# A change to a kernel

A Trainium2 kernel in raw Bass. Each change is traced through the code before it is run; then its result is given, and at the end why.

## The inputs

From the reference program:

~~~python
kernel_name = 'mk_seq_preln_d2_jaxref_r8_4417a1'
~~~

The reference program's inputs, by name, type and shape:

~~~text
L0_attn_x: float32 [2, 1024, 128]
L0_attn_ln1_g: float32 [2, 128]
L0_attn_ln1_b: float32 [2, 128]
L0_attn_ln2_g: float32 [2, 128]
L0_attn_ln2_b: float32 [2, 128]
L0_attn_wq: float32 [2, 128, 128]
L0_attn_bq: float32 [2, 128]
L0_attn_wk: float32 [2, 128, 128]
L0_attn_bk: float32 [2, 128]
L0_attn_wv: float32 [2, 128, 128]
L0_attn_bv: float32 [2, 128]
L0_attn_wo: float32 [2, 128, 128]
L0_attn_w1: float32 [2, 128, 512]
L0_attn_b1: float32 [2, 512]
L0_attn_w2: float32 [2, 512, 128]
L0_ffn_wqkv: float32 [2, 128, 1536]
L0_ffn_q_scale: float32 [2, 64]
L0_ffn_k_scale: float32 [2, 64]
L0_ffn_wo: float32 [2, 512, 128]
L0_ffn_ln_g: float32 [2, 128]
L0_ffn_ln_b: float32 [2, 128]
L0_ffn_w1: float32 [2, 128, 682]
L0_ffn_b1: float32 [2, 682]
L0_ffn_w2: float32 [2, 341, 128]
L0_ffn_b2: float32 [2, 128]
L1_attn_qkv_w: float32 [128, 384]
L1_attn_qkv_b: float32 [384]
L1_attn_rq_w: float32 [128, 32]
L1_attn_rq_b: float32 [32]
L1_attn_rkv_w: float32 [128, 64]
L1_attn_rkv_b: float32 [64]
L1_attn_rout_w: float32 [32, 128]
L1_attn_rout_b: float32 [128]
L1_attn_out_w: float32 [128, 128]
L1_attn_out_b: float32 [128]
L1_attn_gl_w: float32 [8, 1]
L1_attn_gr_w: float32 [8, 1]
L1_ffn_Wr: float32 [128, 64]
L1_ffn_br: float32 [64]
L1_ffn_Wup: float32 [64, 128, 32]
L1_ffn_bup: float32 [64, 32]
L1_ffn_Wgate: float32 [64, 128, 32]
L1_ffn_bgate: float32 [64, 32]
L1_ffn_Wdown: float32 [64, 32, 128]
L1_ffn_bdown: float32 [64, 128]
~~~

## The kernel

This version passes the check below. Parts that the changes do not touch are left out, as marked.

~~~python
from collections import namedtuple
from contextlib import ExitStack
import numpy as np
import concourse.bass as bass
from concourse import mybir
P = 128
T = 2048
SEQ = 1024
NB = T // SEQ
NT = T // P
TPS = SEQ // P
CH = 512
NCH = T // CH
# ... lines 14 to 20 left out
E = 64
# ... lines 22 to 25 left out
EBLK = E * EH // P
# ... lines 27 to 36 left out
def build(nc, a, out):
    ctx = ExitStack()
    with ctx, nc.allow_non_contiguous_dma(reason="biases as columns, one element per partition"):
        uses = {}
        def sb(name, shape, dt=F32, stack=ctx):
            uses[name] = uses.get(name, 0) + 1
            return stack.enter_context(nc.sbuf_tensor(name if uses[name] == 1 else f"{name}_{uses[name]}", shape, dt))
        groups = {}
        def sems(phase, names, stack=ctx):
            if (phase, stack) not in groups:
                groups[phase, stack] = [stack.enter_context(nc.semaphore(f"{phase}_{n}")) for n in names.split()]
# ... lines 48 to 62 left out
        psb = ctx.enter_context(nc.psum_tensor("psb", [P, 8, CH], F32))
        X = sb("X", [P, T])
        H = sb("H", [P, T])
        XL = sb("XL", [P, T])
        ident = sb("ident", [P, P])
# ... lines 68 to 71 left out
        centre = sb("centre", [P, P])
        centres = [sb(f"centre{i}", [P, P]) for i in range(2)]
        eps = sb("eps", [P, 1])
        eps2 = sb("eps2", [P, 1])
        bank = [psb[:, i, :] for i in range(8)]
        def cs(c):
            return slice(c * CH, (c + 1) * CH)
# ... lines 79 to 83 left out
        def layer_norm(tag, src, dst, gain=None, bias=None, loads=None, shift=False, add=None, shifted=None, then=None, squares=None, twice=None, armed=None, entry=None, split=None):
# ... lines 85 to 87 left out
            with ExitStack() as st:
# ... lines 89 to 94 left out
                def spread_again(pe, c):
# ... lines 96 to 100 left out
                    for j in range(4):
                        t = 4 * c + j
                        last = pe.transpose(again(c)[:, j * P:(j + 1) * P], rstd1[:, t:t + 1].broadcast_to([P, P]), ident[:])
# ... lines 104 to 108 left out
                with nc.Block() as block:
                    if loads is not None:
                        @block.sync
                        def _(sp):
                            sp.wait_ge(loaded, loads(sp, loaded))
                    if then is not None:
                        @block.sync
                        def _(sp):
# ... lines 117 to 119 left out
                        if then.side is not None or split is not None:
                            @block.gpsimd
                            def _(pool):
                                if split is not None:
                                    split.lower_weights(pool)
# ... lines 125 to 127 left out
                    def _(pe):
                        def deviate(c):
# ... lines 130 to 135 left out
                            else:
                                last = pe.matmul(bank[c], centre[:], src[:, cs(c)], start=True, stop=True)
# ... lines 138 to 143 left out
                        def distribute(c):
# ... lines 145 to 147 left out
                            for j in range(4):
                                t = 4 * c + j
                                last = pe.transpose(psb[:, 6 + c % 2, j * P:(j + 1) * P], rstd[:, t:t + 1].broadcast_to([P, P]), ident[:])
                            last.then_inc(spread, 1)
                        if add is not None:
                            for i in range(6):
                                pe.matmul(psb[:, 7, 0:P], centre[:], ident[:], start=True, stop=True)
# ... lines 155 to 175 left out
                        if shifted is not None:
                            for i in range(6):
                                pe.matmul(psb[:, 0, 0:P], centre[:], ident[:], start=True, stop=True)
                    @block.scalar
                    def _(act):
# ... lines 181 to 183 left out
                        if split is not None:
                            split.upper_weights(act)
# ... lines 186 to 201 left out
                        def finish(c):
                            act.wait_ge(scaled, c + 1)
                            if split is not None:
                                act.activation(split.high[:, cs(c)], dst[:, cs(c)], ACT.Identity, bias=bias).then_inc(normed, 1)
# ... lines 206 to 218 left out
                    if shifted is not None:
                        @block.gpsimd
                        def _(pool):
# ... lines 222 to 225 left out
                    def _(dve):
# ... lines 227 to 259 left out
                        def lower(c):
                            dve.wait_ge(normed, c + 1)
                            dve.scalar_tensor_tensor(out=split.rest[:, cs(c)], in0=dst[:, cs(c)], scalar=bias, in1=split.high[:, cs(c)],
                                                     op0=ALU.add, op1=ALU.subtract).then_inc(split.rested, 1)
                        scale(0)
                        invert(1)
                        if split is not None:
                            lower(0)
                        scale(1)
                        if then is not None:
                            if split is not None:
# ... lines 271 to 281 left out
        def full_attention(tag, QH, QL, KH, KL, V, scale, result, bias, loads):
# ... lines 283 to 288 left out
            with ExitStack() as st:
# ... lines 290 to 303 left out
                with nc.Block() as block:
                    @block.sync
                    def _(sp):
                        sp.wait_ge(loaded, loads(sp, loaded))
                    @block.gpsimd
                    def _(pool):
# ... lines 310 to 315 left out
                    def _(pe):
                        def scores(u):
                            n, h = units[u]
                            b = n // TPS
                            if u >= 2:
                                pe.wait_ge(exped, u - 1)
                            for i, (q, k) in enumerate(((QH, KH), (QH, KL), (QL, KH))):
                                for a2 in range(2):
                                    r = slice(64 * a2, 64 * a2 + 64)
                                    keys = slice(b * SEQ + a2 * CH, b * SEQ + (a2 + 1) * CH)
                                    last = pe.matmul(bank[2 * (u % 2) + a2], q[r, h, n * P:(n + 1) * P], k[r, h, keys], start=(i == 0), stop=(i == 2),
                                                     tile_position=(64 * a2, 0), skip_group_check=True)
                            last.then_inc(scored, 1)
                        def turn(u):
                            pe.wait_ge(scaled, u + 1)
                            for a2 in range(2):
# ... lines 332 to 335 left out
                                for j in range(4):
                                    k = 4 * a2 + j
                                    last = pe.transpose(psb[:, turn_bank(u, a2), j * P:(j + 1) * P], pr[:, u % NP, k * P:(k + 1) * P], ident[:])
# ... lines 339 to 350 left out
                        scores(0)
                        scores(1)
                        for n in range(NT):
                            if n + 1 < NT:
                                scores(2 * n + 2)
                                scores(2 * n + 3)
# ... lines 357 to 362 left out
                    def _(dve):
# ... lines 364 to 400 left out
                    def _(act):
# ... lines 402 to 421 left out
        def window_attention(tag, Q, K, V, VS, masks, prs, pt, scale, weights, dst, first):
# ... lines 423 to 428 left out
            with ExitStack() as st:
# ... lines 430 to 438 left out
                with nc.Block() as block:
                    @block.sync
                    def _(sp):
                        first.fetch(sp)
                    @block.gpsimd
                    def _(pool):
# ... lines 445 to 451 left out
                    def _(pe):
                        def scores(n):
                            b, half, j = groups[n]
                            t = first_token(n)
                            if n >= 2:
                                pe.wait_ge(exped, n - 1)
                            for odd in range(2):
                                for h in range(2):
                                    r = slice(64 * h, 64 * h + 64)
                                    pe.matmul(psb[64 * odd:64 * odd + 64, 2 * (n % 2) + h, :], identb[r, r], masks[r, half or odd, :],
                                              start=True, stop=False, tile_position=(64 * h, 64 * odd), skip_group_check=True)
                            for k in range(HW // 2):
                                for odd in range(2):
                                    for h in range(2):
                                        r = slice(64 * h, 64 * h + 64)
                                        q = t + (2 * k + odd) * 64
                                        o = P + q - 64
                                        last = pe.matmul(psb[64 * odd:64 * odd + 64, 2 * (n % 2) + h, k * P:(k + 1) * P], Q[r, j, q:q + 64],
                                                         K[r, j, o:o + P], start=False, stop=True, tile_position=(64 * h, 64 * odd),
                                                         skip_group_check=True)
                            last.then_inc(scored, 1)
                        def turn(n):
                            pe.wait_ge(scaled, n + 1)
                            for a2, kept in enumerate((kept_a, kept_v)):
                                if n:
                                    pe.wait_ge(kept, n)
                                for w in range(4):
                                    last = pe.transpose(psb[:, 4 + a2, w * P:(w + 1) * P], prs[n % NP][:, 4 * a2 + w, :], ident[:])
# ... lines 480 to 500 left out
                        first.multiply(pe, scores)
                        for n in range(NG + 1):
                            if n + 2 < NG:
                                scores(n + 2)
# ... lines 505 to 514 left out
                    def _(dve):
# ... lines 516 to 558 left out
                    def _(act):
# ... lines 560 to 574 left out
                        first.activate(act, exp)
                        for n in range(NG + 1):
                            if n + 1 < NG:
                                exp(n + 1)
                            if n:
                                keep(n - 1)
                clear(first.flags + g)
        def local_maxima(tag, Q, KM, masks, ends, first, MT):
            NG = 2 * NT
            g = scored, maxed, split, turned, moved, cleared = sems("maxima", "scored maxed split turned moved cleared")
            with ExitStack() as st:
                mx = sb(f"{tag}_mx", [P, NT, 4, 4], stack=st)
                parts = sb(f"{tag}_parts", [P, 2, 4, 8, 4], BF16, stack=st)
                rest = sb(f"{tag}_rest", [P, 2, 4, 4], stack=st)
                def sview(k):
                    return psb[:, 4 * (k % 2):4 * (k % 2) + 4, 0:2 * WIDE].rearrange("p j (u x) -> p j u x", u=2)
                def turns(k):
                    n = k // 2 - 2
                    return n if k % 2 == 0 and n >= 0 else None
                with nc.Block() as block:
                    @block.tensor
                    def _(pe):
                        def turn(n, k):
                            pe.wait_ge(split, 5 * (n + 1))
                            flat = parts[:, n % 2, :, :, :].rearrange("p j s h -> p (j s h)")
                            for c in range(4):
                                for j in range(4):
                                    r = slice(32 * c, 32 * c + 32)
                                    last = pe.matmul(psb[32 * j:32 * j + 32, 4 * (k % 2) + c, 2 * WIDE:2 * WIDE + 32], flat[r, 32 * j:32 * j + 32], identb[r, r],
                                                     start=True, stop=True, tile_position=(32 * c, 32 * j), skip_group_check=True)
                            last.then_inc(turned, 1)
                        def scores(k):
                            n, half = divmod(k, 2)
                            b, t = divmod(n, TPS)
                            for c in range(4):
                                for j in range(4):
                                    r = slice(32 * j, 32 * j + 32)
                                    o = sview(k)[32 * c:32 * c + 32, j, :, :]
                                    if t == 0:
                                        m = first[r, c, :].unsqueeze(1).broadcast_to([32, 2, WIDE])
                                    else:
                                        m = masks[r, :, :].unsqueeze(1).broadcast_to([32, 2, 2, 32])
                                        o = ends(o)
                                    pe.matmul(o, identb[r, r], m, start=True, stop=False, tile_position=(32 * j, 32 * c), skip_group_check=True)
                            for c in range(4):
                                for j in range(4):
                                    r = slice(32 * j, 32 * j + 32)
                                    x = t * P + 32 * c
                                    last = pe.matmul(sview(k)[32 * c:32 * c + 32, j, :, :], Q[r, n * P + 32 * c:n * P + 32 * c + 32],
                                                     KM[r, 2 * half:2 * half + 2, b, x:x + WIDE], start=False, stop=True,
                                                     tile_position=(32 * j, 32 * c), skip_group_check=True)
                            last.then_inc(scored, 1)
# ... lines 627 to 644 stand in the diff
                        def move(n, k):
                            dve.wait_ge(turned, n + 1)
                            dve.tensor_copy(MT[:, n // TPS, n % TPS * P:(n % TPS + 1) * P].rearrange("p (c x) -> p c x", c=4),
                                            psb[:, 4 * (k % 2):4 * (k % 2) + 4, 2 * WIDE:2 * WIDE + 32]).then_inc(moved, 1)
                        for k in range(NG):
                            n, half = divmod(k, 2)
                            dve.wait_ge(scored, k + 1)
                            dve.tensor_reduce(mx[:, n, :, 2 * half:2 * half + 2], sview(k), AX, ALU.max).then_inc(maxed, 1)
                            if turns(k) is not None:
                                move(turns(k), k)
                        for n in (NT - 2, NT - 1):
                            move(n, NG + n - (NT - 2))
                    @block.gpsimd
                    def _(pool):
                        pool.memset(parts[:], 0.0).then_inc(cleared, 1)
                        pool.wait_ge(cleared, 1)
                        for n in range(NT):
                            step = chain(pool, split, 5 * n)
                            pool.wait_ge(maxed, 2 * n + 2)
                            if n >= 2:
                                pool.wait_ge(turned, n - 1)
                            m = mx[:, n, :, :]
                            step(pool.tensor_copy(parts[:, n % 2, :, 0, :], m))
                            step(pool.tensor_tensor(rest[:, 0, :, :], m, parts[:, n % 2, :, 0, :], ALU.subtract))
                            step(pool.tensor_copy(parts[:, n % 2, :, 1, :], rest[:, 0, :, :]))
                            step(pool.tensor_tensor(rest[:, 1, :, :], rest[:, 0, :, :], parts[:, n % 2, :, 1, :], ALU.subtract))
                            step(pool.tensor_copy(parts[:, n % 2, :, 2, :], rest[:, 1, :, :]))
                clear(g)
        def local_attention(tag, K, QM, VM, MT, masks, minus, ident2, halves, scale, result, bias, acc, ahead, tail):
            NG = 2 * NT
            NP = 2
            g = scored, exped, mixed, cleared, added, parted, joined, swapped, biased, inverted, normed, pooled = sems(
                "local", "scored exped mixed cleared added parted joined swapped biased inverted normed pooled")
            with ExitStack() as st:
                pt = sb(f"{tag}_pt", [P, NP, 4, 2, BROAD], stack=st)
                sums = sb(f"{tag}_sums", [P, P], stack=st)
                mine = sb(f"{tag}_mine", [P, 2, 2, P], stack=st)
                both = sb(f"{tag}_both", [P, 2, 2, P], stack=st)
                sview = psb[:, 0:4, 0:2 * BROAD].rearrange("p j (u x) -> p j u x", u=2)
                def vview(n, c):
                    return psb[:, 4 + 2 * (n % 2) + c, 0:2 * BROAD].rearrange("p (v x) -> p v x", v=2)
                with nc.Block() as block:
                    @block.gpsimd
                    def _(pool):
                        pool.memset(acc, 0.0).then_inc(cleared, 1)
                        for n in range(NT):
                            m = mine[:, n % 2, :, :]
                            j = both[:, n % 2, :, :]
                            x = acc[:, :, n * P:(n + 1) * P]
                            pool.wait_ge(added, 2 * n + 2)
                            for i in range(2):
                                if n or i:
                                    pool.wait_ge(joined, 2 * n + i)
# ... lines 698 to 704 left out
                    def _(pe):
                        def scores(k, side):
                            n, half = divmod(k, 2)
                            b, t = divmod(n, TPS)
                            if k:
                                pe.wait_ge(exped, 2 * k - 1 + side)
                            for e in range(2):
                                for c in range(2):
                                    for j in (2 * side, 2 * side + 1):
                                        r = slice(32 * j, 32 * j + 32)
                                        o = sview[64 * c:64 * c + 64, j, :, :].rearrange("p u (e x) -> p u e x", x=64)[:, :, 0:3:2, :]
                                        pe.matmul(o, ident2[r, e, :], masks[r, e, :, :].unsqueeze(1).broadcast_to([32, 2, 2, 64]),
                                                  start=(e == 0), stop=False, tile_position=(32 * j, 64 * c), skip_group_check=True)
                            for c in range(2):
                                for j in (2 * side, 2 * side + 1):
                                    r = slice(32 * j, 32 * j + 32)
                                    q = n * P + 64 * c
                                    pe.matmul(sview[64 * c:64 * c + 64, j, :, :], K[r, q:q + 64], QM[r, 2 * half:2 * half + 2, q:q + BROAD],
                                              start=False, stop=False, tile_position=(32 * j, 64 * c), skip_group_check=True)
                            for u in range(2):
                                for c in range(2):
                                    for j in (2 * side, 2 * side + 1):
                                        r = slice(32 * j, 32 * j + 32)
                                        q = t * P + 64 * c
                                        last = pe.matmul(sview[64 * c:64 * c + 64, j, u, :], minus[r, 2 * half + u, :], MT[r, b, q:q + BROAD], start=False, stop=True,
                                                         tile_position=(32 * j, 64 * c), skip_group_check=True)
                            last.then_inc(scored, 1)
# ... lines 732 to 745 left out
                        scores(0, 0)
                        scores(0, 1)
                        for k in range(NG):
                            if k + 1 < NG:
                                scores(k + 1, 0)
                                scores(k + 1, 1)
# ... lines 752 to 754 left out
                    def _(act):
# ... lines 756 to 764 left out
                    def _(dve):
# ... lines 766 to 848 left out
        with ExitStack() as st:
# ... lines 850 to 875 left out
            for l in range(LAYERS):
                with ExitStack() as sa:
# ... lines 878 to 885 left out
                    with ExitStack() as sc:
# ... lines 887 to 962 left out
                        if l == 0:
                            landed, turned, made = sems("start", "landed turned made")
                            with ExitStack() as sx:
                                xtok = sb("xtok", [P, NT, P], stack=sx)
                                def draw(sp):
                                    sp.dma_start(ident[:], a["c_ident"]).then_inc(landed, 16)
                                    sp.dma_start(xtok[:], a["L0_attn_x"].rearrange("b (n p) d -> p (b n) d", p=P)).then_inc(landed, 16)
                                    assert issue(sp, armed, attention_weights(0) + [(rot[:], a["c_rot"])]) == ARMED
                                def turn(pe):
                                    pe.wait_ge(landed, 32)
                                    for c in range(NCH):
                                        for j in range(4):
                                            last = pe.transpose(psb[:, 4 + c, j * P:(j + 1) * P], xtok[:, 4 * c + j, :], ident[:])
                                        last.then_inc(turned, 1)
                                def prepare(dve, moved):
# ... lines 978 to 984 left out
                                    dve.tensor_scalar(centre[:], ident[:], 1.0 / P, None, ALU.subtract)
# ... lines 986 to 988 left out
                                def complete(dve):
                                    for i in range(2):
                                        r = slice(64 * i, 64 * i + 64)
                                        dve.tensor_scalar(centres[i][r, :], ident[r, :], 1.0 / P, None, ALU.subtract)
                                    dve.tensor_copy(identb[:], ident[:])
# ... lines 994 to 1001 left out
                with ExitStack() as sa:
                    sg = sb("A_sg", [P, 2, CH], stack=sa)
                    hb = sb("A_hb", [P, 2, CH], stack=sa)
                    XH, XR = (sb(f"A_X{n}", [P, T], F32R, stack=sa) for n in "HR")
# ... lines 1006 to 1079 left out
                    layer_norm("n2", H, XL, g2[:, 0:1], b2n[:, 0:1], entry=Entry([summed], spare, project, attend, None, None),
                               split=Split(XH, XR, rested, upper_weights, lower_weights),
# ... lines 1082 to 1087 left out
        with ExitStack() as st:
            layer_norm("n3", X, H, add=H, shifted=XL)
            for l in range(LAYERS):
                with ExitStack() as sa:
# ... lines 1092 to 1098 left out
                    with ExitStack() as sc:
# ... lines 1100 to 1133 left out
                        def multiply(pe, scores):
# ... lines 1135 to 1146 left out
                            def turn(n, o, first):
# ... lines 1148 to 1151 left out
                                for i in range(8):
                                    last = pe.transpose(psb[:, 5 + i // 4, (i % 4) * P:(i % 4 + 1) * P], rs[:, o, i * P:(i + 1) * P], ident[:])
# ... lines 1154 to 1175 left out
                            for o in range(2):
                                pe.wait_ge(squared, NT - 1 + o)
                                pe.wait_ge(roped, NT - 1 + o)
                                scores(o)
# ... lines 1180 to 1289 left out
                with ExitStack() as sa:
                    gl = sb("F_gl", [P, 2, CH], stack=sa)
                    hb = sb("F_hb", [P, 2, CH], stack=sa)
                    XH, XR = (sb(f"F_X{n}", [P, T], F32R, stack=sa) for n in "HR")
# ... lines 1294 to 1322 left out
                    def multiply(pe, ready, distribute):
# ... lines 1324 to 1349 left out
                        if more:
                            for _ in range(10):
                                pe.matmul(psb[:, 0, 0:P], centre[:], ident[:], start=True, stop=True)
# ... lines 1353 to 1393 left out
                    layer_norm("n4", H, XL, lg[:, 0:1], lb[:, 0:1], shift=True,
                               split=Split(XH, XR, rested, upper_weights, lower_weights),
# ... lines 1396 to 1400 left out
        with ExitStack() as st:
            with ExitStack() as sa:
# ... lines 1403 to 1475 left out
                g = (rq_rdy, proj, rq_out, keyed, valued, wturned, wkept, composed, settled, emptied, scored, maxed, split, turned, moved, remoted,
                     rescored, exped, mixed, blanked, inverted, latent, rem_rdy, gate_rdy, gate, diff, prod, out_rdy, added) = sems(
                    "G3", "rq_rdy proj rq_out keyed valued wturned wkept composed settled emptied scored maxed split turned moved remoted "
# ... lines 1479 to 1504 left out
                def multiply(pe, pooled, summed, closed):
# ... lines 1506 to 1518 left out
                    pe.transpose(psb[:, 7, 0:P], wrout[:], ident[:]).then_inc(wturned, 1)
# ... lines 1520 to 1542 left out
                    for f in range(2):
                        pe.wait_ge(split, 5 * (f + 1))
# ... lines 1545 to 1623 left out
                def side(pool):
                    pool.memset(parts[:], 0.0).then_inc(emptied, 1)
                    pool.wait_ge(emptied, 1)
                    for f in range(2):
                        step = chain(pool, split, 5 * f)
# ... lines 1629 to 1706 left out
        with ExitStack() as st:
            wr = sb("M_wr", [P, E], stack=st)
            br = sb("M_br", [P, E], stack=st)
# ... lines 1710 to 1730 left out
            layer_norm("n6", X, XL, loads=lambda sp, sem: issue(
                sp, sem, [(wr[:], a["L1_ffn_Wr"]), (br[:], a["L1_ffn_br"].rearrange("(o e) -> o e", o=1).broadcast_to([P, E])),
                          (qi[:], a["c_ranks"].rearrange("p (o n) -> p o n", o=2)), (tri[:], a["c_before"])] + up_weights(0, 0) + up_weights(1, 1)))
            hall = sb("M_hall", [P, EBLK * T], stack=st)
            SAB = sb("M_SAB", [P, 2, SEQ], stack=st)
            FSF = SAB[0:E, :, :].rearrange("p a n -> p (a n)")
            FS2 = sb("M_FS2", [P, T], F32R, stack=st)
            g = (loaded, load0, load1, load2, up_rdy, gate_rdy, silu, built, logit, soft, shifted, exped, scored, turned, kept,
                 compared, summed, spread, less, tied, counted, rstep, folded, chosen, split, rest, copied, joined, xturned, xkept,
                 down0, down1, picked, fs_rdy, hid, down_n, totalled, inverted, normed, closed, stored) = sems(
                "M0", "loaded load0 load1 load2 up_rdy gate_rdy silu built logit soft shifted exped scored turned kept "
                "compared summed spread less tied counted rstep folded chosen split rest copied joined xturned xkept "
# ... lines 1743 to 1780 left out
            with ExitStack() as sa, nc.Block() as block:
# ... lines 1782 to 1784 left out
                lg = FAB[:, 2, :].rearrange("p (t h e) -> p t h e", h=2, e=E)
# ... lines 1786 to 1810 left out
                def _(sp):
                    issue(sp, load[2], up_weights(2, 2))
                    issue(sp, loaded, [(bd[0:E, :], a["L1_ffn_bdown"]), (bd[E:P, :], a["L1_ffn_bdown"])] + down_weights(0, 0) + down_weights(1, 1))
# ... lines 1814 to 1830 left out
                def _(pe):
# ... lines 1832 to 1844 left out
                    for h in range(2):
                        for t in range(TPS):
                            last = pe.matmul(psb[:, h, t * E:(t + 1) * E], XL[:, (h * TPS + t) * P:(h * TPS + t + 1) * P], wr[:], start=True, stop=True)
# ... lines 1848 to 1851 left out
                    for k in (0, 6):
                        for t in (4, 5, 6, 7, 0, 1, 2, 3) if k == 0 else range(TPS):
                            last = pe.transpose(psb[:, 1 - t // 4 if k == 0 else k + t // 4, (t % 4) * P:(t % 4 + 1) * P], lg[:, t, :, :].rearrange("p h e -> p (h e)"), ident[:])
# ... lines 1855 to 1859 left out
                    for k in reversed(range(NCH)):
                        for n in range(4 * k, 4 * k + 4):
                            last = pe.transpose(Gb[:, n * P:(n + 1) * P], Gc[:, n:n + 1].broadcast_to([P, P]), ident[:])
                        last.then_inc(spread, 1)
                    for i, m in enumerate(reversed(range(NT))):
# ... lines 1865 to 1871 left out
                        if 1 <= i <= NCH:
# ... lines 1873 to 1875 left out
                            for j in range(4):
                                t = 4 * c + j
                                last = pe.transpose(psb[:, 2, j * P:(j + 1) * P], X[:, t * P:(t + 1) * P], ident[:])
# ... lines 1879 to 1893 left out
                    for _ in range(3):
                        pe.matmul(bank[3], fold[:], XL[:, 0:CH], start=True, stop=True)
                    pe.wait_ge(copied, NU)
                    def select(u, c, o):
                        pe.matmul(bank[c % 2], selr[:, o, :], FS2[:, cs(c)], start=True, stop=True).then_inc(fs_rdy, 1)
# ... lines 1899 to 1915 left out
                                if first and u == 1:
                                    base()
                                if c:
                                    down(u - 1, c - 1, o)
                                elif not (first and o == 0):
                                    down(u - 1, NCH - 1, 1 - o)
                                if c == 0 and not first:
                                    pe.wait_ge(down_load[o], i * 2 * 16)
                    def base():
                        pe.wait_ge(loaded, 16 * 6)
                        pe.wait_ge(xkept, NCH)
                        for t in range(NT):
                            if t % 4 == 0:
                                pe.wait_ge(rest, t // 4 + 1)
                            fs = FS2[:, t * P:(t + 1) * P]
                            pe.matmul(psb[:, 4 + t // 4, t % 4 * P:(t % 4 + 1) * P], fs.bitcast(F32), bd[:],
                                      start=(t % 4 == 0), stop=False, skip_group_check=True)
                        for t in range(NT):
                            last = pe.matmul(psb[:, 2, 2 * t:2 * t + 2], FS2[:, t * P:(t + 1) * P], ones2[:], start=True, stop=True)
                        last.then_inc(totalled, 1)
                    pair(0, True)
                    with pe.Fori(1, PAIRS) as i:
                        pair(i, False)
                    down(EBLK * NCH - 1, NCH - 1, 1)
                @block.scalar
                def _(act):
                    def unit(u):
                        b, c = divmod(u, NCH)
                        act.wait_ge(up_rdy, u + 1)
                        act.activation(hall[:, b * T + c * CH:b * T + (c + 1) * CH], bank[pair_bank[u]], ACT.Silu, bias=bu[:, b % 3:b % 3 + 1]).then_inc(silu, 1)
                        act.wait_ge(gate_rdy, u + 1)
                        if u >= SLOTS:
                            act.wait_ge(joined, u - SLOTS + 1)
                        act.activation(gate_of(u), bank[pair_bank[u] + 1], ACT.Identity, bias=bg[:, b % 3:b % 3 + 1]).then_inc(copied, 1)
                    for h in range(2):
                        act.wait_ge(shifted, h + 1)
                        act.activation(lg[:, :, h, :], lg[:, :, h, :], ACT.Exp).then_inc(exped, 1)
                    unit(0)
                    unit(1)
                    act.wait_ge(turned, 2)
                    act.activation(ST[:, :], psb[:, 6:8, :].rearrange("p a n -> p (a n)"), ACT.Identity, scale=sign[:, 0:1]).then_inc(kept, 1)
                    for u in range(2, NU - TAIL):
                        unit(u)
                    for c in range(NCH):
                        act.wait_ge(xturned, c + 1)
                        act.activation(X[:, cs(c)], bank[2], ACT.Copy).then_inc(xkept, 1)
                    for u in range(NU - TAIL, NU - AFTER):
                        unit(u)
                    act.wait_ge(built, 6)
                    act.activation(ones2[:], onesf[:, 0:1].broadcast_to([P, 2]), ACT.Copy)
                    act.wait_ge(loaded, 16 * 6)
                    for o in range(2):
# ... lines 1968 to 1974 stand in the diff
                        for o in range(2):
                            act.wait_ge(down_load[o], i * 2 * 16)
                            act.wait_ge(fs_rdy, (2 * i + o - 1) * NCH)
                            act.activation(selr[:, o, :], sel[:, o, :], ACT.Copy).then_inc(picked, 1)
                    act.wait_ge(joined, NU)
                    act.wait_ge(inverted, 2)
                    act.wait_ge(down_n, EBLK * NCH - NCH + 1)
                    for t in range(4):
                        act.activation(H[:, t * P:(t + 1) * P], psb[:, 4, t * P:(t + 1) * P], ACT.Identity,
                                       scale=rden[:, 2 * t:2 * t + 1]).then_inc(inverted, 1)
                @block.gpsimd
                def _(pool):
                    pool.memset(onesf[:], 1.0)
                    pool.memset(onesb[:], 1.0)
                    step = chain(pool, built)
                    step(pool.memset(carry[:], 0.0))
                    for r in range(2):
                        rows = slice(r * E, (r + 1) * E)
                        for h in range(2):
                            step(pool.tensor_copy(fold[rows, h * E:(h + 1) * E], ident[rows, rows]))
                    pool.tensor_copy(carry[0:E, E:P], ident[0:E, 0:E]).then_inc(built, 1)
                    for u in range(NU):
                        pool.wait_ge(copied, u + 1)
                        if u == NU - AFTER:
                            pool.wait_ge(rest, NCH)
                        pool.tensor_tensor(hall_of(u), hall_of(u), gate_of(u), ALU.mult).then_inc(joined, 1)
                    pool.wait_ge(joined, NU)
                    pool.wait_ge(xkept, 1)
                    pool.wait_ge(inverted, 6)
                    pool.tensor_tensor(H[:, cs(0)], H[:, cs(0)], X[:, cs(0)], ALU.add).then_inc(closed, 1)
                @block.vector
                def _(dve):
                    for h in range(2):
                        dve.memset(sign[h * E:(h + 1) * E, :], 1.0 - 2.0 * h)
                    halves = [lg[:, :, h, :] for h in range(2)]
                    tops = [m1[:, h * TPS:(h + 1) * TPS] for h in range(2)]
                    spreads = [t.unsqueeze(2).broadcast_to([P, TPS, E]) for t in tops]
                    step = chain(dve, soft)
                    for h in range(2):
                        dve.wait_ge(logit, h + 1)
                        step(dve.tensor_tensor(halves[h], psb[:, h, :].rearrange("p (t e) -> p t e", e=E),
                                               br[:, :].unsqueeze(1).broadcast_to([P, TPS, E]), ALU.add))
                        step(dve.tensor_reduce(tops[h], halves[h], AX, ALU.max))
                        dve.tensor_tensor(halves[h], halves[h], spreads[h], ALU.subtract).then_inc(shifted, 1)
                    for h in range(2):
                        dve.wait_ge(exped, h + 1)
                        step(dve.tensor_reduce(tops[h], halves[h], AX, ALU.add))
                        step(dve.reciprocal(tops[h], tops[h]))
                        if h == 0:
                            dve.tensor_tensor(halves[h], halves[h], spreads[h], ALU.mult).then_inc(scored, 1)
                        else:
                            dve.scalar_tensor_tensor(out=halves[h], in0=halves[h], scalar=-1.0, in1=spreads[h], op0=ALU.mult, op1=ALU.mult).then_inc(scored, 1)
# ... lines 2027 to 2045 left out
                    step(dve.tensor_scalar(psb[0:E, 0:2, :].rearrange("p a n -> p (a n)"), runs[E:P, :], -1.0, None, ALU.mult))
                    merged = [FAB[:, 0, 0:CH], FAB[:, 0, CH:SEQ]]
                    for h, to in enumerate((merged[0], highs[0])):
                        dve.tensor_tensor(to[0:E, :], runs[0:E, cs(h)], psb[0:E, h, :], ALU.max)
                        step(dve.tensor_tensor(to[E:P, :], runs[0:E, cs(h)], psb[0:E, h, :], ALU.min))
# ... lines 2051 to 2053 left out
                            dve.tensor_tensor(dlo, lo, hi, ALU.max)
                            last = dve.tensor_tensor(dhi, lo, hi, ALU.min)
                        step(last)
                    i = len(full_steps) - 1
                    k = full_steps[-1]
                    whole = FAB[:, 1, :].rearrange("p (m o k) -> p m o k", o=2, k=k)
                    lo, hi = (v.rearrange("p (m k) -> p m k", k=k) for v in (merged[i % 2], highs[i % 2]))
                    dve.tensor_tensor(whole[:, :, 0, :], lo, hi, ALU.max)
                    step(dve.tensor_tensor(whole[:, :, 1, :], lo, hi, ALU.min))
                    ranked = FAB[:, 1, :].rearrange("p (q n) -> p q n", n=GROUP)
                    dve.tensor_reduce(G[:], ranked, AX, ALU.add).then_inc(summed, 1)
                    dve.wait_ge(summed, 1)
                    for h in range(2):
                        for o in range(2):
                            last = dve.tensor_copy(Gc[o * E:(o + 1) * E, h * TPS:(h + 1) * TPS],
                                                   G[h * E:(h + 1) * E, :].rearrange("p (m o) -> p m o", o=2)[:, :, o])
                    last.then_inc(summed, 1)
                    dve.tensor_reduce(Gm[:], ranked, AX, ALU.min)
                    dve.wait_ge(built, 6)
                    for i, m in enumerate(reversed(range(NT))):
                        if i % 4 == 0:
                            dve.wait_ge(spread, i // 4 + 1)
                        if i >= 2:
                            dve.wait_ge(counted, i - 1)
                        s = Gc[:, m:m + 1]
                        dve.tensor_scalar(less_b[:, m % 2, m * P:T], Gb[:, m * P:T], s, None, ALU.is_le, ALU.add, accum_out=fewer[:, m:m + 1]).then_inc(less, 1)
                        dve.scalar_tensor_tensor(out=tied_b[:, m % 2, :], in0=Gb[:, m * P:(m + 1) * P], scalar=s, in1=tri[:],
                                                 op0=ALU.is_equal, op1=ALU.mult).then_inc(tied, 1)
                    dve.wait_ge(less, NT)
                    dve.wait_ge(counted, NT)
                    step = chain(dve, rstep)
                    w1, w2, w3 = (FAB[:, i, :] for i in range(3))
                    step(dve.tensor_tensor(picks[:], psb[:, 3, 0:NT], fewer[:], ALU.subtract))
                    step(dve.tensor_tensor(picks[:], picks[:], qi[:, 1, :], ALU.is_lt))
                    step(dve.tensor_reduce(need[:, 0:1], picks[:], AX, ALU.add))
                    dve.wait_ge(folded, 1)
                    step(dve.tensor_copy(need[:, 1:2], psb[:, 2, 0:1]))
                    step(dve.scalar_tensor_tensor(out=picks[:], in0=qi[:, 0, :], scalar=need[:, 1:2], in1=Gm[:], op0=ALU.is_equal, op1=ALU.mult))
                    step(dve.tensor_scalar(need[:, 2:3], need[:, 1:2], 0.0, BIG, ALU.is_equal, ALU.mult))
                    step(dve.tensor_reduce(need[:, 3:4], picks[:], AX, ALU.add))
                    dve.wait_ge(folded, 2)
                    step(dve.tensor_tensor(need[:, 4:5], need[:, 2:3], psb[:, 2, 2:3], ALU.add))
                    dve.wait_ge(kept, 1)
                    step(dve.tensor_scalar(w2, ST[:, :], need[:, 4:5], None, ALU.is_equal, ALU.add, accum_out=need[:, 6:7]))
                    step(dve.tensor_scalar(w1, ST[:, :], need[:, 4:5], None, ALU.is_gt, ALU.add, accum_out=need[:, 5:6]))
                    step(dve.tensor_tensor_scan(w3, onesf[:, 0:1].broadcast_to([P, SEQ]), w2, 0.0, ALU.mult, ALU.add))
                    dve.wait_ge(folded, 3)
                    step(dve.scalar_tensor_tensor(out=need[:, 0:1], in0=need[:, 1:2], scalar=float(GROUP), in1=psb[:, 2, 4:5],
                                                  op0=ALU.mult, op1=ALU.subtract))
                    step(dve.scalar_tensor_tensor(out=w3, in0=w3, scalar=need[:, 0:1], in1=w2, op0=ALU.is_le, op1=ALU.mult))
                    step(dve.tensor_tensor(w1, w1, w3, ALU.add))
                    def choose(c):
# ... lines 2106 to 2111 stand in the diff
                        dve.wait_ge(split, c + 1)
                        dve.wait_ge(chosen, c + 1)
                        dve.tensor_tensor(FS2[E:P, cs(c)], FSF[:, cs(c)], FS2[0:E, cs(c)], ALU.subtract).then_inc(rest, 1)
                    def pair(i, first):
                        for o in range(2):
                            for c in range(NCH):
                                u = (2 * i + o) * NCH + c
                                dve.wait_ge(fs_rdy, u + 1)
                                if not (first and o == 0 and c < 2):
                                    dve.wait_ge(down_n, u - 1)
                                dve.tensor_tensor(hb[:, c % 2, :], hall[:, ds((2 * i + o) * T + c * CH, CH)], bank[c % 2],
                                                  ALU.mult).then_inc(hid, 1)
                                if first and u == 3:
                                    dve.wait_ge(totalled, 1)
                                    dve.tensor_scalar(rden[:], psb[:, 2, 0:2 * NT], 1e-6, None, ALU.add).then_inc(inverted, 1)
                                    dve.wait_ge(inverted, 1)
                                    dve.reciprocal(rden[:], rden[:]).then_inc(inverted, 1)
                    dve.wait_ge(joined, NU - AFTER)
                    pair(0, True)
                    pair(1, False)
                    dve.wait_ge(joined, NU)
                    with dve.Fori(2, PAIRS) as i:
                        pair(i, False)
                    dve.wait_ge(inverted, 2)
                    dve.wait_ge(xkept, NCH)
                    for t in range(4, NT):
                        if t % 4 == 0:
                            dve.wait_ge(down_n, EBLK * NCH - NCH + t // 4 + 1)
                        dve.scalar_tensor_tensor(out=H[:, t * P:(t + 1) * P], in0=psb[:, 4 + t // 4, t % 4 * P:(t % 4 + 1) * P],
                                                 scalar=rden[:, 2 * t:2 * t + 1], in1=X[:, t * P:(t + 1) * P],
                                                 op0=ALU.mult, op1=ALU.add).then_inc(normed, 1)
def constants():
    f = np.float32
    c = {"c_ident": np.eye(P, dtype=f)}
    freqs = (f(2.0) ** np.linspace(0.0, np.log2(10.0 / 2.0), 16).astype(f)).astype(f)
    coords = (1.0 + np.arange(SEQ)).astype(f)
    rad = ((coords[:, None] * freqs).astype(f) * f(np.pi)).astype(f)
    first, second = np.tile(np.cos(rad), (1, 2)), np.tile(np.sin(rad), (1, 2))
    rot = np.ones((SEQ, 64), f)
    rot[:, :32] = second + first * np.where(np.arange(32) % 2 == 0, f(-1), f(1))
    c["c_rot"] = np.ascontiguousarray(np.tile(rot, (1, 2)).T)
    half = np.arange(0, 64, 2).astype(f)
    inv = (f(1.0) / (f(10000.0) ** (half / f(64)))).astype(f)
    t = np.arange(SEQ).astype(f)
    fr = t[:, None] * inv[None, :]
    fr = np.concatenate([fr, fr], -1)
    base = ((half + f(0.4 * 64)) / f(1.4 * 64)).astype(f)
    sc = (base[None, :] ** ((t - SEQ // 2) / f(32))[:, None]).astype(f)
    sc = np.concatenate([sc, sc], -1)
    sgn = np.where(np.arange(64) < 32, f(-1), f(1))
    tabs = [np.cos(fr) * sc, np.sin(fr) * sc * sgn, np.cos(fr) / sc, np.sin(fr) / sc * sgn]
    c["c_xpos"] = np.ascontiguousarray(np.stack([x.reshape(TPS, P, 64).transpose(1, 0, 2).reshape(P, TPS * 64) for x in tabs], 1)
# ... lines 2164 to 2186 left out
    parts += [np.where((g < 8) & (l >= 8 * t + g), f(NEG), f(0)) for t in range(TPS) for _ in range(2)]
# ... lines 2188 to 2191 left out
    c["c_select"] = np.tile((np.arange(E)[:, None] == np.arange(E * EH)[None, :] // EH).astype(f), (2, 1))
    c["c_before"] = (np.arange(P)[:, None] < np.arange(P)[None, :]).astype(f)
    i, m = np.arange(P)[:, None], np.arange(NT)[None, :]
    c["c_ranks"] = np.concatenate([NT * (i // E) + m + 1, BUDGET - P * (NT - m) + 0 * i], 1).astype(f)
# ... lines 2196 to 2219 left out
~~~

## The check

Each version is built for the chip and then run in the instruction-level simulator with its race detector on. The run must end, and the outputs must be finite and agree with the reference within bounds. A version can fail by a data race, a semaphore race, a deadlock, NaN or inf, wrong values, a read of memory that it has not written, or a refusal by the build. The simulator fills memory that was never written with NaN and refuses most reads of bytes that still belong to an earlier tile.

## Change 1, to the kernel above

~~~diff
--- before.py
+++ after.py
@@ -627,18 +627,21 @@
                         for k in range(NG):
                             if k >= 2:
                                 pe.wait_ge(maxed, k - 1)
+                            scores(k)
+                            if turns(k) is not None:
                                 if turns(k - 2) is not None:
                                     pe.wait_ge(moved, turns(k - 2) + 1)
-                            if turns(k) is not None:
                                 if turns(k) == 0:
                                     pe.wait_ge(cleared, 1)
                                 turn(turns(k), k)
-                            scores(k)
                         for n in (NT - 2, NT - 1):
                             k = NG + n - (NT - 2)
                             pe.wait_ge(maxed, k - 1)
                             if turns(k - 2) is not None:
                                 pe.wait_ge(moved, turns(k - 2) + 1)
+                            if n == NT - 1:
+                                for _ in range(7):
+                                    pe.matmul(psb[:, 4, P:2 * P], centre[:], ident[:], start=True, stop=True)
                             turn(n, k)
                     @block.vector
                     def _(dve):
@@ -1968,7 +1971,7 @@
                         act.activation(selr[:, o, :], sel[:, o, :], ACT.Copy).then_inc(picked, 1)
                     for u in range(NU - AFTER, NU):
                         unit(u)
-                    for c in range(NCH):
+                    for c in range(1, NCH):
                         act.wait_ge(chosen, c + 1)
                         act.activation(FS2[0:E, cs(c)], FSF[:, cs(c)], ACT.Copy).then_inc(split, 1)
                     with act.Fori(1, PAIRS) as i:
@@ -2106,6 +2109,8 @@
                         r = slice(c // 2 * E, (c // 2 + 1) * E)
                         dve.tensor_tensor(FSF[:, cs(c)], w1[r, cs(c % 2)], ST[r, cs(c % 2)], ALU.mult).then_inc(chosen, 1)
                     choose(0)
+                    dve.wait_ge(chosen, 1)
+                    dve.tensor_copy(FS2[0:E, cs(0)], FSF[:, cs(0)]).then_inc(split, 1)
                     for c in range(NCH):
                         if c + 1 < NCH:
                             choose(c + 1)
~~~

### Trace

1. The diff, hunk by hunk.
- Hunk 1a, `local_maxima`, TensorE loop: `scores(k)` moves ahead of `turn`. The `moved` wait moves under `if turns(k) is not None`, so it now follows `scores(k)`. Touches banks `4*(k%2)..+3` and semaphores `maxed moved cleared scored turned split`.
- Hunk 1b, tail: seven matmuls into `psb[:, 4, P:2*P]` before `turn(15, 33)`.
- Hunk 2, ScalarE: the copy into `FS2[0:E, cs(c)]` starts at c = 1.
- Hunk 3, VectorE: `wait_ge(chosen, 1)`, then a copy of chunk 0 into `FS2[0:E, cs(0)]` that increments `split`.

2. Numbers for hunk 1a. NT = 16, NG = 32. `turns(k)` is k/2 − 2 for even k ≥ 4 and None for odd k. Every in-loop turn therefore has even k and lands in banks 0–3, columns `2*WIDE:2*WIDE+32`. Odd k uses banks 4–7.

3. VectorE order per trip: `wait_ge(scored, k+1)`, `tensor_reduce(..., sview(k), ...)` with `then_inc(maxed, 1)`, then `move`, which does `wait_ge(turned, n+1)` and copies from the same four banks.

4. Old TensorE order at k = 4: `turn(0, 4)`, then `scores(4)`, whose last matmul increments `scored` to 5. The Trainium skill page "PSUM — Partial Sum Buffer" states that matmuls start and complete in program order. So `scored` = 5 covered the turn's writes as well, and the reduce met a quiet bank.

5. New order at k = 4: `wait_ge(maxed, 3)`, `scores(4)` raises `scored` to 5, `wait_ge(cleared, 1)`, then `turn(0, 4)`. The turn's only wait is `pe.wait_ge(split, 5)`, which GpSimd meets after `maxed` ≥ 2. Does anything hold the turn behind reduce 4? That would need `maxed` ≥ 5 or `moved` ≥ 1, and neither wait is there: `turns(2)` is None. VectorE is released by `scored` = 5 and reads banks 0–3 on all 128 partitions. Meanwhile TensorE writes `psb[32*j:32*j+32, c, 2*WIDE:2*WIDE+32]` for c, j in 0..3, which is every quadrant of those banks. The columns are disjoint from `0:2*WIDE`. The same page says that two engines on one bank × quadrant collide even at different addresses. The two accesses are unordered.

6. Middle and last trips. At k = 16, the waits before `turn(6, 16)` are `maxed` ≥ 15, `moved` ≥ 6 and `split` ≥ 35. `split` ≥ 35 implies `maxed` ≥ 14. Reduce 16 is the 17th increment, so none of these covers it. At k = 30, `turn(13, 30)` has `maxed` ≥ 29 and `moved` ≥ 13, while reduce 30 is increment 31. The same gap appears on all 14 even trips from 4 to 30.

7. The displaced `moved` wait. At k = 6, `scores(6)` now has only `maxed` ≥ 5, meaning reduce 4 is done. VectorE issues `move(0, 4)` after reduce 4, and it reads banks 0–3. `scores(6)` writes banks 0–3 with `start=True` before `wait_ge(moved, 1)`. This is a second unordered pair on the same banks and quadrants, again on disjoint columns.

8. Values and liveness under hunk 1a. The turn's `start=True` clears written-bits after `scores(k)` has ended its group. The next `scores` opens with `start=True` on the same bank and quadrant, so no sum is lost. For deadlock at k = 6: `moved` ≥ 1 needs `turned` ≥ 1, already issued at k = 4. `split` ≥ 10 needs `maxed` ≥ 4, which is available. No cycle forms.

9. Hunk 1b. For n = 15, k = 33: `wait_ge(maxed, 32)` covers reduce 31, the last reader of banks 4–7. `turns(31)` is None. The VectorE work that can overlap is `move(14, 32)`, which reads banks 0–3. The dummies go to bank 4, ahead of `turn(15, 33)` in program order, and `move(15, 33)` follows `turned` ≥ 16. The output is 128 fp32 columns, inside one bank, and the operands match the other dummy matmuls on `centre` and `ident` in shape. `centre` and `ident` are written in the start phase. The `maxed` wait closes this one.

10. Hunks 2 and 3. `split` still totals 4: one increment from VectorE and three from ScalarE. Could `wait_ge(split, 1)` be met by ScalarE's chunk 1 instead? ScalarE waits on `chosen` ≥ 2, which comes from `choose(1)`, issued after the new copy. VectorE's queue is strict FIFO, but the printed lines hold no wait on `split` between the copy and `choose(1)`. Whether the detector counts the two `split` increments as ordered is uncertain, and the Trainium skill does not say. The copy's read of `FSF[:, cs(0)]` is covered by `wait_ge(chosen, 1)`. Input and output both start at partition 0, over 64 partitions and 512 columns. VectorE already writes the F32R tile `FS2` in the subtract. This phase runs after `local_maxima`, judging by its place in the file; the call sites are left out.

11. Weighing. No new operand points to a build refusal. The turn against reduce k (steps 5 and 6) lacks an ordering on every even trip from k = 4, whatever the schedule. The pair in step 7 follows at k = 6. The `split` doubt is only possible and comes later. The remaining uncertainty is whether the detector flags disjoint columns of one bank; the check lists a PSUM bank conflict as a data race. The expected first failure is a PSUM bank conflict on banks 0–3 at k = 4 of `local_maxima`.

Verdict before the run: it fails with a data race (chance of passing: 14 in 100).

### Result

The version failed with a data race.

~~~text
PsumBankConflict: PSUM bank conflict (core 0): DVE READ(psb) and the earlier PE WRITE(psb) both use PSUM bank 0, partitions 0-31, and nothing orders them: the earlier instruction is PE instruction #4109 and engine DVE is only synchronized with PE instructions through #4108.
Prior Instruction I-9734 :  PE Matmult wait:S[maxima_split]>=5 out=[dt.float32@psb_set+320:[[4096, 32], [1, 32]]] in=[dt.bfloat16@identb_set:[[128, 32], [1, 32]], dt.bfloat16@G2_parts_set:[[256, 32], [1, 32]]] start_tensor_calc=True stop_tensor_calc=True tile_size=(32, 32) tile_position=(0, 0) 
Current Instruction I-10930 : DVE TensorReduce wait:S[maxima_scored]>=5 out=[dt.float32@G2_mx_set+32:[[256, 128], [4, 4], [1, 2]]] in=[dt.float32@psb_set:[[4096, 128], [512, 4], [160, 2], [1, 160]]] op=AluOpType.max axis=AxisListType.X  update:S[maxima_maxed]++1
~~~

## Trying a fix

Step 5 found this pair: DVE's I-10930 is the reduce released by `maxima_scored` >= 5, and PE's I-9734 is `turn(0, 4)`, gated only by `maxima_split` >= 5. Before each in-loop turn, a wait for reduce k is needed; step 7's `moved` wait must return ahead of `scores(k)`.

~~~diff
--- before.py
+++ after.py
@@ -628,8 +628,9 @@
                             if k >= 2:
                                 pe.wait_ge(maxed, k - 1)
+                                if turns(k - 2) is not None:
+                                    pe.wait_ge(moved, turns(k - 2) + 1)
                             scores(k)
                             if turns(k) is not None:
-                                if turns(k - 2) is not None:
-                                    pe.wait_ge(moved, turns(k - 2) + 1)
+                                pe.wait_ge(maxed, k + 1)
                                 if turns(k) == 0:
                                     pe.wait_ge(cleared, 1)
~~~

`maxed` >= k + 1 puts every turn after reduce k, and `moved` puts `scores(k)` after the last move from its banks. No cycle forms: reduce k needs only `scores(k)`, while `move` needs the turn and follows the reduce. The main remaining risk is `split` with two incrementing engines; ScalarE's increments follow `choose(1)`, which stands behind the VectorE copy in one queue, so that order should count. The seven matmuls into bank 4 are a smaller risk. Chance of passing: 85 in 100.

The patched version passed the check.

The run confirms that the patched order passes; it was not run on a chip. The patch cures the fault with `scores(k)` still first, and gives up any overlap of an in-loop turn with reduce k. The forecast's "every turn after reduce k" is too wide: the two tail turns, at k = 32 and 33, have no reduce k. Neither the `moved` wait nor the tail matmuls were tested alone. The printed tail waits need no mending. The try's "gated only by" is too narrow: `turn(0, 4)` also stands behind `maxed` >= 3 and `cleared` >= 1, and neither covers reduce 4.

## Why change 1 failed

The deciding rule is in the Trainium skill page "PSUM — Partial Sum Buffer": two engines must not use one bank × quadrant at once, even at disjoint columns. Before the change the turn preceded `scores(k)`, and matmuls complete in program order, so `scored` covered both. A chip would be harmed whenever the two accesses overlap: the page reports status 1004 and wrong data for colliding readers (not run here).

The trace in hindsight. One clause of step 11 is false: the printed check does not list a PSUM bank conflict as a data race; only the result shows that it counts as one. Step 5 decided the case, and the result settles step 11's doubt: the detector flags disjoint columns of one bank.

Step 7's second fault, `scores(6)` against `move(0, 4)`, follows from the code but was not run separately. The patched version lacks it, because the `moved` wait precedes `scores(k)` again.

The patched version keeps the seven tail matmuls and the VectorE copy, so the checker accepts step 9's closure. Step 10's doubt about `split` has an answer: an increment that a `wait_ge` did not count is safe when it is ordered after those that the wait counted. ScalarE's increments follow `choose(1)`, which is behind the copy in VectorE's queue. The pass settles nothing about the chip. Steps 6 and 8 relied on the left-out `chain`, and step 10 guessed the phase order from file position.

To carry over. When two groups of matmuls into the same PSUM banks swap order, check which group's increment releases the other engine's read, and whether any TensorE write to that bank × quadrant now follows the increment with nothing that orders it after the read, even at disjoint columns. Check also which writes each moved wait no longer precedes.
